# A change to a kernel

A Trainium2 kernel in raw Bass. Each change is traced through the code before it is run; then its result is given, and at the end why.

## The inputs

From the reference program:

~~~python
kernel_name = 'mk_adaln_d2_jaxref_r4_7a7f5b'
~~~

The reference program's inputs, by name, type and shape:

~~~text
L0_attn_query: float32 [4, 512, 512]
L0_attn_key: float32 [2, 512, 512]
L0_attn_value: float32 [2, 512, 512]
L0_attn_Wqkv: float32 [1536, 512]
L0_attn_Wproj: float32 [512, 512]
L0_attn_bproj: float32 [512]
L0_ffn_gate_w: float32 [512, 8]
L0_ffn_w1: float32 [8, 512, 2048]
L0_ffn_b1: float32 [8, 2048]
L0_ffn_w2: float32 [8, 2048, 512]
L0_ffn_b2: float32 [8, 512]
L0_ffn_wd: float32 [8, 512, 32]
L0_ffn_wu: float32 [8, 32, 512]
L0_ffn_sw1: float32 [512, 2048]
L0_ffn_sb1: float32 [2048]
L0_ffn_sw2: float32 [2048, 512]
L0_ffn_sb2: float32 [512]
L0_ffn_swd: float32 [512, 32]
L0_ffn_swu: float32 [32, 512]
L0_c: float32 [4, 512]
L0_wmod: float32 [512, 3072]
L1_ffn_Wr: float32 [512, 8]
L1_ffn_Wg: float32 [8, 512, 352]
L1_ffn_Wu: float32 [8, 512, 352]
L1_ffn_Wd: float32 [8, 352, 512]
L1_c: float32 [4, 512]
L1_wmod: float32 [512, 3072]
~~~

## The kernel

This version passes the check below. Parts that the changes do not touch are left out, as marked.

~~~python
import math
from contextlib import ExitStack
import concourse.bass as bass
from concourse import mybir
F32 = mybir.dt.float32
F32R = mybir.dt.float32r
I32 = mybir.dt.int32
U32 = mybir.dt.uint32
ALU = mybir.AluOpType
ACT = mybir.ActivationFunctionType
AX = mybir.AxisListType
P = 128
B, S, D = 4, 512, 512
T = B * S
NT = T // P
TB = S // P
# ... lines 17 to 21 left out
FC = F // P
# ... lines 23 to 29 left out
SA, CA, GA, SB_, CB, GB = range(6)
def flat(ap):
    return ap.rearrange("p a d -> p (a d)")
def tile_of(buf, index):
    if isinstance(index, int):
        return buf[:, index, :]
    return flat(buf[:, bass.ds(index, 1), :])
# ... lines 37 to 40 left out
EARLY = 2
class Core:
    def __init__(self, nc, stack, ins, out):
# ... lines 44 to 47 left out
        self.eps = self.sb("eps", [P, 1])
        self.early_mean, self.early_rstd = (self.sb(f"early_{n}", [P, EARLY * TB]) for n in ("mean", "rstd"))
# ... lines 50 to 54 left out
        self.dispatch1 = nc.dram_tensor("dispatch1", (E * T + SPARE * P, D), F32, kind="Internal").ap()
# ... lines 56 to 61 left out
    def sem(self, name):
        if name not in self.sems:
            self.sems[name] = self.nc.alloc_semaphore(name)
# ... lines 65 to 73 left out
class Modulation:
    BANKS = 3
# ... lines 76 to 82 left out
        self.rows = k.sb("mod_rows_sb", [P, self.BANKS, D], stack=st)
# ... lines 84 to 145 left out
def project_qkv(k):
    nc, ins = k.nc, k.ins
    GEN = 4
# ... lines 149 to 153 left out
    stats_done, var_done, sd_done, rstd_done, shift_done = (
# ... lines 155 to 167 left out
    G = {u: n for n, u in enumerate(uses)}
    with ExitStack() as st:
# ... lines 170 to 174 left out
        stats = k.sb("ln1_stats", [P, NT, 6], stack=st)
        mean_var = k.sb("ln1_mean_var", [P, NT, 2], stack=st)
        sd, rstd, shift = (k.sb(f"ln1_{s}", [P, NT], stack=st) for s in ("sd", "rstd", "shift"))
# ... lines 178 to 195 left out
        with nc.Block() as block:
# ... lines 197 to 235 left out
            def _(act):
                def center(b):
                    act.wait_ge(var_done, TB * (b + 1))
                    act.activation(sd[:, b * TB:(b + 1) * TB], mean_var[:, b * TB:(b + 1) * TB, 1], ACT.Sqrt,
                                   bias=k.eps[:, 0:1]).then_inc(sd_done, 1)
                    act.wait_ge(shift_done, b + 1)
                    for i in range(TB):
                        t = b * TB + i
                        act.activation(x[:, b % 2, i, :], x[:, b % 2, i, :], ACT.Identity, scale=rstd[:, t:t + 1],
                                       bias=shift[:, t:t + 1]).then_inc(centered, 1)
                def take_h(b, c):
# ... lines 247 to 251 left out
                    scale, bias = cols[:, CA, c, b:b + 1], cols[:, SA, c, b:b + 1]
                    act.activation(hraw[:, c % 2, :], bank(("hT", b, c)), ACT.Identity, scale=scale,
                                   bias=bias).then_inc(raw_done, 1)
                    act.activation(hh[:, b % 2, c, :], bank(("hT", b, c)), ACT.Identity, scale=scale,
                                   bias=bias).then_inc(gen_free[G[("hT", b, c)] % GEN], 1)
# ... lines 257 to 295 left out
            def _(pe):
                def turn(b, c):
                    pe.wait_ge(centered, TB * (b + 1))
                    wait_freed(pe, ("hT", b, c))
                    for i in range(TB):
                        mm = pe.transpose(bank(("hT", b, c))[:, i * P:(i + 1) * P],
                                          x[:, b % 2, i, c * P:(c + 1) * P], k.ident[:, :])
                    mm.then_inc(gen_full[G[("hT", b, c)] % GEN], 1)
# ... lines 304 to 402 left out
def attention0(k, ctx_t, wproj):
# ... lines 404 to 416 left out
    with ExitStack() as st:
# ... lines 418 to 427 left out
        ctx, den = k.ps("a0_ctx", [P, S], st), k.ps("a0_den", [P, S], st)
# ... lines 429 to 433 left out
        with nc.Block() as block:
# ... lines 435 to 493 left out
            def _(pe):
# ... lines 495 to 528 left out
                def count(g, p):
                    pe.wait_ge(summed, 8 * g + 4 * p + 4)
                    if p == 0 and g > 0:
                        pe.wait_ge(den_taken, g)
                    for a in range(4):
                        mm = pe.matmul(den[HN * a:HN * (a + 1), :], ones[:, :], sums[:, p, a, :],
                                       start=(p == 0), stop=(p == 1))
                    mm.then_inc(den_part, 1)
# ... lines 537 to 540 left out
                for g in range(GROUPS):
# ... lines 542 to 548 left out
                    if g > 0:
                        count(g - 1, 1)
# ... lines 551 to 581 left out
                    count(g, 0)
                    weigh(g, 3)
                count(GROUPS - 1, 1)
            @block.scalar
            def _(act):
# ... lines 587 to 591 left out
                def take_ctx(g):
# ... lines 593 to 595 left out
                    act.copy(ctx_raw[:, g % 2, :], ctx[:, :]).then_inc(ctx_taken, 1)
# ... lines 597 to 622 left out
            def _(dve):
# ... lines 624 to 630 left out
                def normalize(g):
# ... lines 632 to 635 left out
                    dve.reciprocal(rec[:, :], den_raw[:, g % 2, :]).then_inc(recip_done, 1)
                    dve.wait_ge(recip_done, g + 1)
                    dve.tensor_tensor(ctx_t[:, g // B, g % B, :], ctx_raw[:, g % 2, :], rec[:, :],
                                      ALU.mult).then_inc(ctx_done, 1)
# ... lines 640 to 655 left out
class NormPass:
    def __init__(self, k, st, name, *which, sems, before=0, early=0, place=None, copies=1):
        self.k, self.which, self.before, self.early, self.copies = k, which, before, early, copies
        place = place or (lambda n, *shape: k.sb(f"{name}_{n}", [P, *shape], stack=st))
        self.gate_loaded, self.mod_loaded = k.sem(f"{sems}_gate_loaded"), k.sem(f"{sems}_mod_loaded")
        self.mod = place("mod", 3, D)
        self.delta = place("delta", TB, D)
        self.delta_ready, self.gated, self.added = (k.sem(f"{sems}_{s}") for s in ("delta_ready", "gated", "added"))
        self.h = place("h", copies * TB, D)
        self.stats = k.sb(f"{name}_stats", [P, TB, 6], stack=st)
        self.mean_var = k.sb(f"{name}_mean_var", [P, TB, 2], stack=st)
        self.sd = k.sb(f"{name}_sd", [P, TB], stack=st)
        self.rstd = k.sb(f"{name}_rstd", [P, TB], stack=st)
        self.bias, self.bias_done = k.sb(f"{name}_bias", [P, TB], stack=st), k.sem(f"{name}_bias_done")
        self.stats_done, self.var_done, self.sd_done, self.rstd_done, self.centered, self.scaled, self.h_ready = (
            k.sem(f"{sems}_{s}") for s in ("stats_done", "var_done", "sd_done", "rstd_done", "centered", "scaled", "h_ready"))
    def count(self, b, tiles=0):
        return TB * (self.before + b) + tiles
    def h_tile(self, b, i):
        return self.h[:, b % self.copies * TB + i, :]
    def count_x(self, b, tiles=0):
        return self.count(b - self.early, tiles)
    def load_gate(self, eng, b):
        eng.wait_ge(self.gated, self.count_x(b))
        eng.dma_start(self.mod[:, 0, :], self.k.mod_tile(*self.which[0], b)).then_inc(self.gate_loaded, 16)
    def load_mod(self, eng, b):
        eng.wait_ge(self.h_ready, self.count(b))
        for n in (1, 2):
            eng.dma_start(self.mod[:, n, :], self.k.mod_tile(*self.which[n], b)).then_inc(self.mod_loaded, 16)
    def wait_gate(self, eng, b):
        eng.wait_ge(self.gate_loaded, 16 * (self.before + b - self.early + 1))
    def wait_mod(self, eng, b):
        eng.wait_ge(self.mod_loaded, 32 * (self.before + b + 1))
    def gate(self, pool, b):
        self.wait_gate(pool, b)
        for i in range(TB):
            pool.wait_ge(self.delta_ready, self.count_x(b, i + 1))
            pool.tensor_tensor(self.delta[:, i, :], self.delta[:, i, :], self.mod[:, 0, :],
                               ALU.mult).then_inc(self.gated, 1)
    def add(self, dve, b):
        for i in range(TB):
            x = tile_of(self.k.x, b * TB + i)
            dve.wait_ge(self.gated, self.count_x(b, i + 1))
            dve.tensor_tensor(x, x, self.delta[:, i, :], ALU.add).then_inc(self.added, 1)
    def statistics(self, dve, b):
        wait_alone(dve, self.added, self.count_x(b, TB), self.k.passed)
        for i in range(TB):
            dve.bn_stats(self.stats[:, i, :], tile_of(self.k.x, b * TB + i)).then_inc(self.stats_done, 1)
        wait_alone(dve, self.stats_done, self.count_x(b, TB), self.k.passed)
        for i in range(TB):
            dve.bn_aggr(self.mean_var[:, i, :], self.stats[:, i, :]).then_inc(self.var_done, 1)
    def root(self, act, b):
        act.wait_ge(self.var_done, self.count_x(b, TB))
        act.activation(self.sd[:, :], self.mean_var[:, :, 1], ACT.Sqrt, bias=self.k.eps[:, 0:1]).then_inc(self.sd_done, 1)
    def columns(self, dve, b):
        dve.wait_ge(self.sd_done, self.before + b - self.early + 1)
        dve.wait_ge(self.centered, self.count(b))
        dve.reciprocal(self.rstd[:, :], self.sd[:, :]).then_inc(self.rstd_done, 1)
        dve.wait_ge(self.rstd_done, self.before + b - self.early + 1)
        dve.scalar_tensor_tensor(out=self.bias[:, :], in0=self.mean_var[:, :, 0], scalar=-1.0, in1=self.rstd[:, :],
                                 op0=ALU.mult, op1=ALU.mult).then_inc(self.bias_done, 1)
    def center_by_columns(self, act, b):
        act.wait_ge(self.bias_done, b + 1)
# ... lines 719 to 744 stand in the diff
            pool.wait_ge(self.centered, self.count(b, i + 1))
            pool.tensor_tensor(self.h_tile(b, i), self.h_tile(b, i), self.mod[:, 1, :], ALU.mult).then_inc(self.scaled, 1)
    def shift(self, dve, b):
        self.wait_mod(dve, b)
        for i in range(TB):
            dve.wait_ge(self.scaled, self.count(b, i + 1))
            dve.tensor_tensor(self.h_tile(b, i), self.h_tile(b, i), self.mod[:, 2, :], ALU.add).then_inc(self.h_ready, 1)
class RouterPass:
    def __init__(self, k, st, name, w_name, norm, logits, before=0, banks=None, place=None):
        self.k, self.norm, self.logits, self.w_name, self.before = k, norm, logits, w_name, before
        self.w_loaded = k.sem(f"{name}_w_loaded")
        place = place or (lambda n, *shape: k.sb(f"{name}_{n}", [P, *shape], stack=st))
        self.w = place("w", KC, E)
        self.h_t = place("h_t", 2, KC, P)
# ... lines 759 to 762 left out
    def count(self, b, tiles=0):
        return TB * (self.before + b) + tiles
    def load(self, eng):
        eng.dma_start(self.w[:, :, :], self.k.ins[self.w_name]).then_inc(self.w_loaded, 16)
    def tensor(self, pe, b):
        pe.wait_ge(self.w_loaded, 16)
        def logits_of(i):
            pe.wait_ge(self.t_taken, self.count(b, i + 1))
            for c in range(KC):
                mm = pe.matmul(self.l_psum[:, i, :], self.h_t[:, i % 2, c, :], self.w[:, c, :],
                               start=(c == 0), stop=(c == KC - 1))
            mm.then_inc(self.tile_routed, 1)
        for i in range(TB):
            pe.wait_ge(self.norm.h_ready, self.norm.count(b, i + 1))
            pe.wait_ge(self.t_taken, self.count(b, max(i - 1, 0)))
            for c in range(KC):
                mm = pe.transpose(self.t_psum[:, i % 2, c, :], self.norm.h_tile(b, i)[:, c * P:(c + 1) * P], self.k.ident[:, :])
            mm.then_inc(self.t_full, 1)
            if i == 0:
                pe.wait_ge(self.logits_taken, self.before + b)
# ... lines 783 to 793 stand in the diff
        dve.wait_ge(self.t_full, self.count(b))
class Routing:
    def __init__(self, k, name, stack):
        self.weight = k.sb(f"{name}_weight", [P, 2, NT], stack=stack)
        self.steps = 0
        self.filled = k.sb(f"{name}_filled", [P, E], I32, stack=stack)
        self.scatter_row = k.sb(f"{name}_scatter_row", [P, 2, NT], U32, stack=stack)
        assert T % P == 0
        self.gather_row = k.sb(f"{name}_gather_row", [P, 2, NT], U32, stack=stack)
class Scatter:
    def __init__(self, k, name, slots, h_rows, routing, dispatch):
        self.slots, self.ring, self.h_rows, self.routing, self.dispatch = slots, len(slots), h_rows, routing, dispatch
        self.loaded = [k.sem(f"{name}_loaded{i}") for i in range(self.ring)]
        self.scattered = [k.sem(f"{name}_done{i}") for i in range(self.ring)]
# ... lines 808 to 823 left out
def project_and_experts0(k, ctx_t, wproj, logits, routing):
# ... lines 825 to 840 left out
    early_first, early_second, early_sum, early_gated, early_added = (
        sem(f"early_{n}") for n in ("first", "second", "sum", "gated", "added"))
    zeros_ready, rows_cleared = sem("zeros_ready"), sem("rows_cleared")
    early_stats, early_var, early_sd = (sem(f"early_{n}") for n in ("stats", "var", "sd"))
# ... lines 845 to 854 left out
    with ExitStack() as st:
# ... lines 856 to 862 left out
        bias = sb("bproj", [P, D])
# ... lines 864 to 879 left out
        router = RouterPass(k, st, "r0", "gate_w", norm, logits, banks=(
# ... lines 881 to 898 left out
        FIRST, LAST = SHARED_FIRST, B + E - 1
        def region(rows, v, tiles):
            shared, experts = rows
# ... lines 902 to 938 left out
        with nc.Block() as block:
            @block.sync
            def _(sp):
# ... lines 942 to 977 left out
                def clear_rows(v):
                    sp.wait_ge(zeros_ready, 1)
                    rows = k.dispatch1[0:E * T, :].rearrange("(r p n) d -> r p n d", r=E, p=P)[bass.ds(v - FIRST, 1)]
# ... lines 981 to 983 left out
                def load_early():
                    sp.wait_ge(router.logits_taken, B)
                    sp.wait_ge(xt_full, KC * (LAST + 1))
                    sp.wait_ge(y_stored, 16 * EARLY)
                    for b in range(EARLY):
                        sp.dma_start(norm.mod[:, b, :], k.mod_tile(0, GB, b)).then_inc(early_gates, 16)
# ... lines 990 to 994 left out
                sp.dma_start(bias[:, :], ins["bproj"].broadcast_to([P, D])).then_inc(proj_loaded, 16)
# ... lines 996 to 1003 left out
                for b in range(B):
                    if b + 1 < B:
                        norm.load_gate(sp, b + 1)
                    for i in range(TB):
                        sp.wait_ge(norm.h_ready, norm.count(b, i + 1))
# ... lines 1009 to 1021 left out
            def _(pool):
# ... lines 1023 to 1032 left out
                def gate(t):
                    if t == 0:
                        pool.wait_ge(early_gates, 16 * EARLY)
                    pool.wait_ge(early_sum, t + 1)
                    delta = norm.delta[:, t % TB, :]
                    pool.tensor_tensor(delta, delta, norm.mod[:, t // TB, :], ALU.mult).then_inc(early_gated, 1)
                def body(v, w, tiles, after):
                    for c in range(FC):
# ... lines 1041 to 1043 left out
                        pool.tensor_tensor(w2l[:, c % 2, :], w2_raw[:, c // GROUP % 2, c % GROUP, :],
                                           w2h[:, c % 2, :].bitcast(F32), ALU.subtract).then_inc(w2_split, 1)
# ... lines 1046 to 1073 left out
            def _(pe):
                def turn(v, tiles, c, first=False):
                    before = splits(v)
                    if c == 0:
                        pe.wait_ge(x_loaded, 16 * v + 16)
                        if first:
                            pe.wait_ge(router.t_taken, TB)
                    elif c in (None, 1):
                        if not first:
                            pe.wait_ge(gelu_done, 2 * STEPS * v)
                    else:
                        pe.wait_ge(xt_split, before + c - 1)
                    if c is None:
                        for n in range(KC):
                            mm = pe.transpose(hb[:, 0, n * P:(n + 1) * P], x_raw[:, 4, n * P:(n + 1) * P], k.ident[:, :])
                        mm.then_inc(xt5_full, 1)
                    else:
                        for t in range(4):
                            mm = pe.transpose(hb[:, 2 - c % 2, t * P:(t + 1) * P],
                                              x_raw[:, t, c * P:(c + 1) * P], k.ident[:, :])
                        mm.then_inc(xt_full, 1)
                def body(v, w, tiles, after):
# ... lines 1096 to 1116 left out
                    def output(a, parity, used, turns={}, last=False):
                        if parity is None:
                            pe.wait_ge(y_taken, v)
                            if isinstance(v, int) and v == 0:
                                pe.wait_ge(norm.delta_ready, NT)
# ... lines 1122 to 1182 left out
                def count():
                    pe.wait_ge(tables, 5)
                    pe.wait_ge(onehot_done, 2)
                    pe.wait_ge(router.logits_taken, B)
                    pe.matmul(cp[:, 0, :], earlier[:, :], onehot.rearrange("p k e t -> p (k e t)"), start=True, stop=True)
                    pe.matmul(cp[:, 1, :], ones[:, :], onehot.rearrange("p k e t -> p (k e t)"), start=True,
                              stop=True).then_inc(counted, 1)
# ... lines 1190 to 1204 left out
            def _(act):
# ... lines 1206 to 1223 left out
                def body(v, w, tiles, after):
                    def take(a, dst, width, bias, used):
                        parts = halves(used)
                        for i, (n, rows) in enumerate(parts):
                            wait_alone(act, h_full, 2 * (STEPS * v + a + 1) + i + 1 - len(parts), k.passed)
                            act.activation(dst[:, rows], hb[0:width, i, 0:n], ACT.Gelu,
                                           bias=bias).then_inc(gelu_done, 2 // len(parts))
                    def step(i, n, used):
# ... lines 1232 to 1237 left out
                        bias = b1[:, w * FC + c:w * FC + c + 1] if isinstance(w * FC + c, int) else \
                            b1[:, bass.ds(w * FC + c, 1)]
                        take(c + 1, g_raw[:, (n + 1) % 2, :], P, bias, used)
                    def steps(used):
# ... lines 1242 to 1255 left out
                        if isinstance(v, int) and v == LAST:
# ... lines 1257 to 1261 left out
                            act.activation(early_sds[:, :], early_mean_var[:, :, 1], ACT.Sqrt,
                                           bias=k.eps[:, 0:1]).then_inc(early_sd, 1)
# ... lines 1264 to 1277 left out
                    for t in range(tiles):
                        last = act.copy(y_sb[:, t, :], y[:, t, :])
# ... lines 1280 to 1294 left out
            def _(dve):
# ... lines 1296 to 1374 left out
                def choices():
# ... lines 1376 to 1380 left out
                    for t in range(NT):
                        last = dve.max(best[:, t, :], logits[:, t, :])
# ... lines 1383 to 1386 left out
                    for t in range(NT):
                        last = dve.max_index(index[:, t, :], best[:, t, :], logits[:, t, :])
# ... lines 1389 to 1397 left out
                def rows():
                    dve.wait_ge(counted, 1)
                    dve.wait_ge(tables, 5)
                    step(dve.tensor_copy(line(total), cp[:, 1, :]))
                    step(dve.tensor_tensor_scan(line(incl), running.rearrange("p a t -> p (a t)"), line(total), 0.0,
                                                ALU.mult, ALU.add))
                    yield
                    step(dve.tensor_tensor(ket(place), ket(incl), ket(total), ALU.subtract))
                    step(dve.tensor_tensor(line(place), line(place), cp[:, 0, :], ALU.add))
                    yield
                    step(dve.tensor_tensor(ket(prod), ket(onehot), ket(place), ALU.mult))
                    for c in range(2):
                        step(dve.tensor_reduce(pos[:, c, :], prod[:, c, :, :].rearrange("p e t -> p t e"), AX.X, ALU.add))
                    yield
                    n_first, n_second = incl[:, 0, :, NT - 1], incl[:, 1, :, NT - 1]
                    step(dve.tensor_copy(base[:, 0, :], iotas_f[:, E:2 * E]))
                    step(dve.tensor_scalar(counts[:, 0, :], n_first, float(CAP), None, ALU.min))
                    step(dve.tensor_tensor(base[:, 1, :], base[:, 0, :], counts[:, 0, :], ALU.add))
                    yield
                    step(dve.tensor_scalar(counts[:, 1, :], n_second, float(CAP), None, ALU.min))
                    step(dve.tensor_tensor(routing.filled[:, :], counts[:, 0, :], counts[:, 1, :], ALU.add))
                    step(dve.tensor_tensor(ket(prod), ket(onehot),
                                           base.rearrange("p k (e a) -> p (k e) a", a=1).broadcast_to([P, 2 * E, NT]),
                                           ALU.mult))
                    yield
                    for c in range(2):
                        step(dve.tensor_reduce(row[:, c, :], prod[:, c, :, :].rearrange("p e t -> p t e"), AX.X, ALU.add))
                    step(dve.tensor_tensor(row[:, :, :], row[:, :, :], pos[:, :, :], ALU.add))
                    yield
                    step(dve.tensor_scalar(keep[:, :, :], pos[:, :, :], float(CAP), None, ALU.is_lt))
                    for c in range(2):
                        step(dve.tensor_tensor(routing.weight[:, c, :], best[:, :, c], keep[:, c, :], ALU.mult))
                    yield
                    step(dve.tensor_tensor(pos[:, :, :], row[:, :, :], keep[:, :, :], ALU.mult))
                    step(dve.tensor_copy(routing.gather_row[:, :, :], pos[:, :, :]))
                    yield
                    step(dve.tensor_scalar(keep[:, :, :], keep[:, :, :], -HUGE, HUGE, ALU.mult, ALU.add))
                    step(dve.tensor_tensor(row[:, :, :], row[:, :, :], keep[:, :, :], ALU.add))
                    dve.tensor_copy(routing.scatter_row[:, :, :], row[:, :, :]).then_inc(rows_done, 1)
                chosen, placed = choices(), rows()
                def early_sums(t):
                    delta = norm.delta[:, t % TB, :]
# ... lines 1440 to 1453 left out
                def beside(v, a):
                    if v == 1 and a == 0:
                        dve.memset(bias[:, :], 0.0).then_inc(zeros_ready, 1)
# ... lines 1457 to 1496 left out
class Combine:
    def __init__(self, k, place, routing, source, norm, shared):
        self.k, self.routing, self.source, self.norm, self.shared = k, routing, source, norm, shared
        self.rows = place("rows", 2, TB, D)
# ... lines 1501 to 1504 left out
    def load_shared(self, eng, b):
        eng.wait_ge(self.norm.delta_ready, self.norm.count_x(b))
# ... lines 1507 to 1509 left out
    def gather(self, pool, b):
        pool.wait_ge(self.norm.delta_ready, self.norm.count_x(b))
# ... lines 1512 to 1519 left out
    def first_products(self, act, b):
        act.wait_ge(self.norm.added, self.norm.count_x(b))
        act.wait_ge(self.gathered[0], 16 * TB * (b - self.norm.early + 1))
# ... lines 1523 to 1525 left out
    def sum(self, dve, b):
        delta = self.norm.delta
        dve.wait_ge(self.gathered[1], 16 * TB * (b - self.norm.early + 1))
        for i in range(TB):
            dve.wait_ge(self.first, TB * (b - self.norm.early) + i + 1)
            dve.scalar_tensor_tensor(out=delta[:, i, :], in0=self.rows[:, 1, i, :], scalar=self.weight(1, b, i),
                                     in1=delta[:, i, :], op0=ALU.mult, op1=ALU.add).then_inc(self.second, 1)
        dve.wait_ge(self.shared_loaded, 16 * (b - self.norm.early + 1))
        for i in range(TB):
            dve.wait_ge(self.second, TB * (b - self.norm.early) + i + 1)
            dve.scalar_tensor_tensor(out=delta[:, i, :], in0=self.shared_rows[:, i, :], scalar=0.2,
                                     in1=delta[:, i, :], op0=ALU.mult, op1=ALU.add
                                     ).then_inc(self.norm.delta_ready, 1)
class Routing1:
# ... lines 1540 to 1583 left out
    def subtract_top(self, dve, b, router):
        dve.wait_ge(router.logits_taken, router.before + b + 1)
        top = self.stat[:, 0, :]
        self.step(dve, dve.tensor_reduce(top, self.of(b), AX.X, ALU.max))
        dve.tensor_tensor(self.of(b), self.of(b), top.rearrange("p (t a) -> p t a", a=1).broadcast_to([P, TB, E]),
                          ALU.subtract).then_inc(self.exp_in, 1)
# ... lines 1590 to 1592 left out
    def choose(self, dve, b):
        dve.wait_ge(self.exp_out, b + 1)
        for t in range(TB):
            last = dve.max(self.best[:, t, :], self.of(b)[:, t, :])
        self.step(dve, last)
        for t in range(TB):
            last = dve.max_index(self.index[:, t, :], self.best[:, t, :], self.of(b)[:, t, :])
# ... lines 1600 to 1611 left out
    def count(self, pe, b):
        if b == 0:
            pe.wait_ge(self.consts, 5)
        pe.wait_ge(self.onehot_done, 2 * (b + 1))
        pe.wait_ge(self.rows_done, b)
        pe.matmul(self.psum[:, 0, :], self.earlier[:, :], self.onehot.rearrange("p e k t -> p (e k t)"), start=True, stop=True)
        pe.matmul(self.psum[:, 1, :], self.ones[:, :], self.onehot.rearrange("p e k t -> p (e k t)"), start=True,
                  stop=True).then_inc(self.counted, 1)
    def rows(self, dve, b):
        def line(ap):
            return ap.rearrange("p e k t -> p (e k t)")
        def places(ap):
            return ap.rearrange("p e k t -> p e (k t)")
        dve.wait_ge(self.counted, b + 1)
        if b == 0:
            dve.wait_ge(self.consts, 5)
        step = self.step
        step(dve, dve.tensor_copy(line(self.total), self.psum[:, 1, :]))
        step(dve, dve.tensor_tensor_scan(line(self.incl), self.running.rearrange("p e n -> p (e n)"), line(self.total),
                                         0.0, ALU.mult, ALU.add))
        step(dve, dve.tensor_tensor(places(self.rows_of), places(self.incl), places(self.total), ALU.subtract))
        step(dve, dve.tensor_tensor(line(self.rows_of), line(self.rows_of), self.psum[:, 0, :], ALU.add))
        step(dve, dve.tensor_tensor(places(self.rows_of), places(self.rows_of),
                                    self.base.rearrange("p (e a) -> p e a", a=1).broadcast_to([P, E, self.PLACES]), ALU.add))
        step(dve, dve.tensor_tensor(places(self.rows_of), places(self.rows_of), places(self.onehot), ALU.mult))
        step(dve, dve.tensor_reduce(self.row.rearrange("p k t -> p (k t)"),
                                    self.rows_of.rearrange("p e k t -> p (k t) e"), AX.X, ALU.add))
        dve.tensor_copy(self.routing.gather_row[:, :, b * TB:(b + 1) * TB], self.row[:, :, :]).then_inc(self.rows_done, 1)
        step(dve, dve.tensor_tensor(self.base[:, :], self.base[:, :], self.incl[:, :, 1, TB - 1], ALU.add))
    def scatter(self, pool, b, norm):
        pool.wait_ge(self.rows_done, b + 1)
        for i in range(TB):
            for c in range(2):
                pool.indirect_dma_start(
                    out=self.k.dispatch1,
                    out_offset=bass.IndirectOffsetOnAxis(ap=self.routing.gather_row[:, c, b * TB + i:b * TB + i + 1], axis=0),
                    in_=norm.h_tile(b, i), in_offset=None, bounds_check=self.k.dispatch1.shape[0] - 1, oob_is_err=False,
                ).then_inc(self.scattered[b % 2], 16)
    def wait_scattered(self, eng, b):
        eng.wait_ge(self.scattered[b % 2], 32 * TB * (b // 2 + 1))
    def tiles(self, dve, sb, tile_expert, weights):
# ... lines 1653 to 1657 left out
        step(dve, dve.tensor_tensor(counts[:, 0, :], self.base[:, :], self.iotas_f[:, E:2 * E], ALU.subtract))
# ... lines 1659 to 1661 left out
        step(dve, dve.tensor_tensor_scan(starts[:, 1:], self.ones[:, 0:E], counts[:, 1, :], 0.0, ALU.mult, ALU.add))
# ... lines 1663 to 1668 left out
        step(dve, dve.tensor_scalar(tile_expert[:, 1, :], te[:, :], float(weights.FIRST + 1), float(weights.all_loaded),
                                    ALU.is_ge, ALU.mult))
        step(dve, dve.tensor_tensor(cmp[:, :, :], cmp[:, :, :], all_starts, ALU.mult))
        step(dve, dve.tensor_reduce(starts_at[:, :], cmp[:, :, :], AX.X, ALU.max))
        step(dve, dve.tensor_tensor(starts_at[:, :], number, starts_at[:, :], ALU.subtract))
        step(dve, dve.tensor_scalar(te[:, :], te[:, :], float(NT), float(-NT), ALU.mult, ALU.add))
        step(dve, dve.tensor_tensor(tile_expert[:, 2, :], te[:, :], starts_at[:, :], ALU.add))
def attention1_and_routing(k, routing, logits, weights, tile_expert):
# ... lines 1677 to 1679 left out
    BANKS = 4
    full = [sem(f"full{i}") for i in range(BANKS)]
    free = [sem(f"free{i}") for i in range(BANKS)]
    max_done, negated, inv_done, prob_done = sem("max_done"), sem("negated"), sem("inv_done"), sem("prob_done")
    exp_ready = sem("exp_ready")
    KINDS = ("hT", "scores", "probT", "ctx")
    with ExitStack() as st:
# ... lines 1687 to 1691 left out
        norm1 = NormPass(k, st, "n1", (0, GB), (1, CA), (1, SA), sems="norm_a", before=B, early=EARLY, place=place_of("n1"))
        norm2 = NormPass(k, st, "n2", (1, GA), (1, CB), (1, SB_), sems="norm_b", place=place_of("n2"), copies=2)
        combine = Combine(k, place_of("c0"), routing, k.expert_out, norm1,
                          shared=k.shared_out.rearrange("(r q) d -> r q d", q=S))
        router = RouterPass(k, st, "r1", "wr", norm2, logits, before=B, place=place_of("r1"))
        route = Routing1(k, st, routing, logits)
# ... lines 1698 to 1704 left out
        h = norm1.h
        def turn(kind, b):
            return 4 * b + KINDS.index(kind)
        def wait_full(eng, kind, n, b):
            eng.wait_ge(full[n], turn(kind, b) + 1)
        def wait_free(pe, kind, n, b):
            pe.wait_ge(free[n], turn(kind, b))
        def wait_taken(pe, kind, b):
            for n in range(4):
                pe.wait_ge(free[n], turn(kind, b) + 1)
        with nc.Block() as block:
            @block.sync
            def _(sp):
                norm1.load_mod(sp, 0)
                norm2.load_gate(sp, 0)
                norm2.load_mod(sp, 0)
                router.load(sp)
                combine.load_shared(sp, EARLY)
                norm1.load_gate(sp, EARLY)
                weights.load_first(sp)
                for b in range(B):
                    last = b == B - 1
                    if not last:
                        norm1.load_mod(sp, b + 1)
                        norm2.load_gate(sp, b + 1)
                    if EARLY < b + 2 < B:
                        norm1.load_gate(sp, b + 2)
                        combine.load_shared(sp, b + 2)
                    if not last:
                        norm2.load_mod(sp, b + 1)
            @block.gpsimd
            def _(pool):
                combine.gather(pool, EARLY)
                route.tables(pool)
                for b in range(B):
                    if EARLY <= b + 1 < B:
                        norm1.gate(pool, b + 1)
                    if EARLY < b + 2 < B:
                        combine.gather(pool, b + 2)
                    if b > 0:
                        route.scatter(pool, b - 1, norm2)
                route.scatter(pool, B - 1, norm2)
                for b in (B - 2, B - 1):
                    route.wait_scattered(pool, b)
            @block.tensor
            def _(pe):
                def turn_and_score(b):
                    def turn_one(c, i):
                        return pe.transpose(ps[:, c, i * P:(i + 1) * P], h[:, i, c * P:(c + 1) * P], k.ident[:, :])
                    if b == 0:
                        for i in range(TB):
                            pe.wait_ge(norm1.h_ready, norm1.count(b, i + 1))
# ... lines 1757 to 1760 left out
                    else:
                        pe.wait_ge(norm1.h_ready, norm1.count(b, TB))
# ... lines 1763 to 1767 left out
                    for n in range(KC):
# ... lines 1769 to 1771 left out
                                           start=(i == 0), stop=(i == TB - 1))
                        mm.then_inc(full[n], 1)
                        if n == 2 and b >= 2:
                            route.count(pe, b - 2)
                def body(b, last):
                    pe.wait_ge(prob_done, KC * b + KC)
                    for c in range(KC):
                        wait_free(pe, "probT", c, b)
                        for n in range(KC):
                            mm = pe.transpose(ps[:, c, n * P:(n + 1) * P], prob[:, n, c * P:(c + 1) * P], k.ident[:, :])
                        mm.then_inc(full[c], 1)
                    wait_taken(pe, "probT", b)
                    for i in range(TB):
                        for c in range(KC):
# ... lines 1786 to 1795 stand in the diff
                    body(b, b == B - 1)
                route.count(pe, B - 1)
            @block.scalar
            def _(act):
                def take_turned(b):
                    for c in range(KC):
                        wait_full(act, "hT", c, b)
                        act.copy(h_t[:, c, :], ps[:, c, :]).then_inc(free[c], 1)
                def exponentials(b):
                    for n in range(KC):
                        act.wait_ge(negated, KC * b + n + 1)
                        act.activation(prob[:, n, :], ps[:, n, :], ACT.Exp, bias=neg[:, n:n + 1],
                                       accum_out=total[:, n:n + 1]).then_inc(free[n], 1)
                take_turned(0)
                exponentials(0)
                for b in range(B):
                    last = b == B - 1
                    if not last and b + 1 >= EARLY:
                        combine.first_products(act, b + 1)
                    for c in range(KC):
                        wait_full(act, "probT", c, b)
                        act.copy(prob_t[:, c, :], ps[:, c, :]).then_inc(free[c], 1)
                    if b > 0:
                        route.exponentials(act, b - 1)
                    if not last:
# ... lines 1821 to 1832 stand in the diff
                norm1.modulate(dve, 0)
                route.begin(dve)
                def body(b, last):
                    for n in range(KC):
                        wait_full(dve, "scores", n, b)
                        dve.tensor_reduce(mx[:, n:n + 1], ps[:, n, :], AX.X, ALU.max).then_inc(max_done, 1)
                        dve.wait_ge(max_done, KC * b + n + 1)
                        dve.tensor_scalar(neg[:, n:n + 1], mx[:, n:n + 1], -1.0, None, ALU.mult).then_inc(negated, 1)
                    for n in range(KC):
                        dve.wait_ge(free[n], turn("scores", b) + 1)
                    dve.reciprocal(inv[:, :], total[:, :]).then_inc(inv_done, 1)
                    dve.wait_ge(inv_done, b + 1)
                    for n in range(KC):
                        dve.tensor_scalar(prob[:, n, :], prob[:, n, :], inv[:, n:n + 1], None,
                                          ALU.mult).then_inc(prob_done, 1)
                    def gate(tiles):
                        for i in tiles:
                            wait_full(dve, "ctx", i, b)
                            dve.tensor_tensor(norm2.delta[:, i, :], ps[:, i, :], norm2.mod[:, 0, :], ALU.mult
                                              ).then_inc(free[i], 1)
                    whole = EARLY <= b + 1 < B
                    if whole:
                        combine.sum(dve, b + 1)
                    if b > 0:
                        route.subtract_top(dve, b - 1, router)
                    if last:
                        route.choose(dve, b - 1)
                    if whole:
# ... lines 1861 to 1871 stand in the diff
                    dve.sem_inc(norm2.delta_ready, TB)
# ... lines 1873 to 1886 stand in the diff
                route.choose(dve, B - 1)
                route.rows(dve, B - 1)
                route.tiles(dve, lambda n, shape, dtype=F32: k.sb(f"rt1_{n}", shape, dtype, stack=st), tile_expert, weights)
class Experts1Weights:
    FULL, REST = INNER // P, INNER % P
    FIRST = 1
    def __init__(self, k, st):
        self.k = k
        self.gate_up_loaded, self.down_loaded = k.sem("e1_gate_up_loaded"), k.sem("e1_down_loaded")
        self.others_loaded = k.sem("e1_others_loaded")
        self.all_loaded = 16 * (E - self.FIRST)
        self.down = k.sb("e1_wd", [P, E * self.FULL, D], stack=st)
        self.down_rest = k.sb("e1_wd_rest", [self.REST, E, D], stack=st)
    def load_down(self, eng):
# ... lines 1901 to 1912 left out
    def load_others(self, eng, experts):
        for e in experts:
            rows = slice(e * KC * 2, (e + 1) * KC * 2)
            eng.dma_start(self.gate_up[:, rows, :], self.k.ins["wgu"][:, rows, :]).then_inc(self.others_loaded, 16)
def experts1(k, weights, tile_expert):
# ... lines 1918 to 1923 left out
    xt_full, xt_taken, g_full, u_full, silu_done, h_ready = (
        sem("xt_full"), sem("xt_taken"), sem("g_full"), sem("u_full"), sem("silu_done"), sem("h_ready"))
    ht_full, ht_taken, y_full, y_taken = sem("ht_full"), sem("ht_taken"), sem("y_full"), sem("y_taken")
    with ExitStack() as st:
# ... lines 1928 to 1938 left out
        py = k.ps("e1_y_psum", [P, D], st)
        def rows(eng, buf, q, p):
            at = eng.value_load(tile_expert[0:1, 2, bass.ds(2 * q + p, 1)], min_val=0, max_val=E * NT + SPARE - 1)
            return buf.rearrange("(t p) d -> t p d", p=P)[bass.ds(at, 1)].rearrange("a p d -> (a p) d")
        def after(q, p):
            return (q, 1) if p == 0 else (q + 1, 0)
        def before(q, p):
# ... lines 1946 to 1955 left out
        with nc.Block() as block:
            @block.sync
            def _(sp):
                def load(q, p, first=False):
                    if not first:
                        sp.wait_ge(xt_full, 2 * q + p - 1)
                    sp.dma_start(x[:, p, :], rows(sp, k.dispatch1, q, p)).then_inc(x_in[p], 16)
# ... lines 1963 to 1974 left out
            def _(pool):
                def store(q, p):
                    pool.wait_ge(y_taken, 2 * q + p + 1)
                    pool.dma_start(rows(pool, k.dispatch1, q, p), y_sb[:, p, :]).then_inc(x_out[p], 16)
# ... lines 1979 to 1985 left out
            def _(pe):
# ... lines 1987 to 2006 left out
                def turn_h(q, p):
                    t = 2 * q + p
                    pe.wait_ge(h_ready, t + 1)
# ... lines 2010 to 2024 left out
                def step(q, p, first, last):
# ... lines 2026 to 2028 left out
                    if not first:
                        pe.wait_ge(h_ready, t - 1)
                    product(q, p, 0, e, g_full)
                    if not first:
                        turn_h(*before(q, p))
                    if not last:
                        turn_x(*after(q, p))
                    product(q, p, 1, e, u_full)
                    if not first:
                        down(*before(q, p), expert(*before(q, p)))
# ... lines 2039 to 2043 left out
            def _(act):
# ... lines 2045 to 2053 left out
                def step(q, p, first, last):
                    t = 2 * q + p
                    act.wait_ge(g_full, t + 1)
                    if not first:
                        act.wait_ge(h_ready, t - 1)
# ... lines 2059 to 2068 left out
            def _(dve):
# ... lines 2070 to 2075 left out
                def step(q, p, first, last):
# ... lines 2077 to 2083 left out
                    dve.tensor_tensor(h[:, p, :], g[:, p, :], pgu[:, 2 * p + 1, 0:INNER], ALU.mult).then_inc(h_ready, 1)
                loop(dve, step)
                take_h(*LAST)
def combine_to_output(k, routing):
    nc = k.nc
    gathered = [k.sem(f"out_gathered{i}") for i in range(B)]
    first, second, gated, added = (
        k.sem("out_first"), k.sem("out_second"), k.sem("norm_b_gated"), k.sem("norm_b_added"))
    gates_loaded, stored = k.sem("out_gates_loaded"), k.sem("out_stored")
    with ExitStack() as st:
        gates = k.sb("out_gates", [P, B, D], stack=st)
        rows = k.sb("out_rows", [P, B, 2, TB, D], stack=st)
        delta = k.sb("out_delta", [P, 2, TB, D], stack=st)
        def weight(c, t):
            return routing.weight[:, c, t:t + 1]
        with nc.Block() as block:
            @block.sync
            def _(sp):
                for b in range(B):
                    sp.dma_start(gates[:, b, :], k.mod_tile(1, GB, b)).then_inc(gates_loaded, 16)
                for b in range(B):
                    sp.wait_ge(added, NT + TB * (b + 1))
# ... lines 2106 to 2119 left out
            def _(act):
                for b in range(B):
                    act.wait_ge(gathered[b], 16 * 2 * TB)
                    if b >= 2:
                        act.wait_ge(added, NT + TB * (b - 1))
# ... lines 2125 to 2128 left out
            def _(dve):
                dve.wait_ge(gates_loaded, 16 * B)
                for b in range(B):
                    d = delta[:, b % 2]
                    for i in range(TB):
                        t = b * TB + i
                        dve.wait_ge(first, t + 1)
                        dve.scalar_tensor_tensor(out=d[:, i, :], in0=rows[:, b, 1, i, :], scalar=weight(1, t),
                                                 in1=d[:, i, :], op0=ALU.mult, op1=ALU.add).then_inc(second, 1)
                    for i in range(TB):
                        dve.wait_ge(second, b * TB + i + 1)
                        dve.tensor_tensor(d[:, i, :], d[:, i, :], gates[:, b, :], ALU.mult).then_inc(gated, 1)
                    for i in range(TB):
                        t = b * TB + i
                        dve.wait_ge(gated, NT + t + 1)
                        dve.tensor_tensor(k.x[:, t, :], k.x[:, t, :], d[:, i, :], ALU.add).then_inc(added, 1)
# ... lines 2145 to 2213 left out
~~~

## The check

Each version is built for the chip and then run in the instruction-level simulator with its race detector on. The run must end, and the outputs must be finite and agree with the reference within bounds. A version can fail by a data race, a semaphore race, a deadlock, NaN or inf, wrong values, a read of memory that it has not written, or a refusal by the build. The simulator fills memory that was never written with NaN and refuses most reads of bytes that still belong to an earlier tile.

## Change 1, to the kernel above

~~~diff
--- before.py
+++ after.py
@@ -719,26 +719,46 @@
         for i in range(TB):
             act.activation(self.h_tile(b, i), tile_of(self.k.x, b * TB + i), ACT.Identity, scale=self.rstd[:, i:i + 1],
                            bias=self.bias[:, i:i + 1]).then_inc(self.centered, 1)
+    def first_pass(self, dve, b, i):
+        t = b * TB + i
+        mean = self.k.early_mean[:, t:t + 1] if b < self.early else self.mean_var[:, i, 0:1]
+        if b >= self.early:
+            dve.wait_ge(self.var_done, self.count_x(b, i + 1))
+        dve.scalar_tensor_tensor(out=self.h_tile(b, i), in0=tile_of(self.k.x, t), scalar=mean,
+                                 in1=self.mod[:, 1, :], op0=ALU.subtract, op1=ALU.mult).then_inc(self.scaled, 1)
+    def second_pass(self, dve, b, i):
+        t = b * TB + i
+        rstd = self.k.early_rstd[:, t:t + 1] if b < self.early else self.rstd[:, i:i + 1]
+        dve.wait_ge(self.scaled, self.count(b, i + 1))
+        dve.scalar_tensor_tensor(out=self.h_tile(b, i), in0=self.h_tile(b, i), scalar=rstd, in1=self.mod[:, 2, :],
+                                 op0=ALU.mult, op1=ALU.add).then_inc(self.h_ready, 1)
     def modulate(self, dve, b):
         self.wait_mod(dve, b)
-        early = b < self.early
         for i in range(TB):
-            t = b * TB + i
-            mean = self.k.early_mean[:, t:t + 1] if early else self.mean_var[:, i, 0:1]
-            if not early:
-                dve.wait_ge(self.var_done, self.count_x(b, i + 1))
-            dve.scalar_tensor_tensor(out=self.h_tile(b, i), in0=tile_of(self.k.x, t), scalar=mean,
-                                     in1=self.mod[:, 1, :], op0=ALU.subtract, op1=ALU.mult).then_inc(self.scaled, 1)
-        if not early:
+            self.first_pass(dve, b, i)
+        if b >= self.early:
             dve.wait_ge(self.sd_done, self.before + b - self.early + 1)
             dve.reciprocal(self.rstd[:, :], self.sd[:, :]).then_inc(self.rstd_done, 1)
             dve.wait_ge(self.rstd_done, self.before + b - self.early + 1)
         for i in range(TB):
-            t = b * TB + i
-            rstd = self.k.early_rstd[:, t:t + 1] if early else self.rstd[:, i:i + 1]
-            dve.wait_ge(self.scaled, self.count(b, i + 1))
-            dve.scalar_tensor_tensor(out=self.h_tile(b, i), in0=self.h_tile(b, i), scalar=rstd, in1=self.mod[:, 2, :],
-                                     op0=ALU.mult, op1=ALU.add).then_inc(self.h_ready, 1)
+            self.second_pass(dve, b, i)
+    def root_of(self, act, b, i):
+        act.wait_ge(self.var_done, self.count_x(b, i + 1))
+        act.activation(self.sd[:, i:i + 1], self.mean_var[:, i, 1:2], ACT.Sqrt, bias=self.k.eps[:, 0:1]).then_inc(self.sd_done, 1)
+    def begin_tile(self, dve, b, i):
+        x = tile_of(self.k.x, b * TB + i)
+        dve.tensor_tensor(x, x, self.delta[:, i, :], ALU.add).then_inc(self.added, 1)
+        dve.wait_ge(self.added, self.count_x(b, i + 1))
+        dve.bn_stats(self.stats[:, i, :], x).then_inc(self.stats_done, 1)
+        dve.wait_ge(self.stats_done, self.count_x(b, i + 1))
+        dve.bn_aggr(self.mean_var[:, i, :], self.stats[:, i, :]).then_inc(self.var_done, 1)
+        self.first_pass(dve, b, i)
+    def end_tile(self, dve, b, i):
+        roots = self.before + b - self.early + i + 1
+        dve.wait_ge(self.sd_done, roots)
+        dve.reciprocal(self.rstd[:, i:i + 1], self.sd[:, i:i + 1]).then_inc(self.rstd_done, 1)
+        dve.wait_ge(self.rstd_done, roots)
+        self.second_pass(dve, b, i)
     def scale(self, pool, b):
         self.wait_mod(pool, b)
         for i in range(TB):
@@ -783,11 +803,13 @@
             else:
                 logits_of(i - 1)
         logits_of(TB - 1)
-    def scalar(self, act, b):
-        for i in range(TB):
+    def scalar(self, act, b, tiles=range(TB)):
+        for i in tiles:
             act.wait_ge(self.t_full, self.count(b, i + 1))
             act.wait_ge(self.tile_routed, self.count(b, max(i - 1, 0)))
             act.copy(self.h_t[:, i % 2, :, :], self.t_psum[:, i % 2, :, :]).then_inc(self.t_taken, 1)
+        if TB - 1 not in tiles:
+            return
         act.wait_ge(self.tile_routed, self.count(b, TB))
         act.copy(self.logits[:, bass.ds(b * TB, TB), :], self.l_psum[:, :, :]).then_inc(self.logits_taken, 1)
     def wait_h_free(self, dve, b):
@@ -1786,10 +1808,10 @@
                             mm = pe.matmul(ps[:, i, :], h_t[:, c, i * P:(i + 1) * P], prob_t[:, c, :],
                                            start=(c == 0), stop=(c == KC - 1))
                         mm.then_inc(full[i], 1)
+                        if last and i == 0:
+                            route.count(pe, b - 1)
                     if not last:
                         turn_and_score(b + 1)
-                    else:
-                        route.count(pe, b - 1)
                     router.tensor(pe, b)
                 turn_and_score(0)
                 for b in range(B):
@@ -1821,12 +1843,17 @@
                         if b + 1 >= EARLY:
                             norm1.root(act, b + 1)
                         take_turned(b + 1)
-                    norm2.root(act, b)
                     if not last:
+                        norm2.root(act, b)
                         exponentials(b + 1)
+                        router.scalar(act, b)
                     else:
+                        for i in range(TB - 1):
+                            norm2.root_of(act, b, i)
+                        router.scalar(act, b, (0, 1))
+                        norm2.root_of(act, b, TB - 1)
                         act.activation(dummy[:, :], k.eps[:, :], ACT.Exp).then_inc(exp_ready, 1)
-                    router.scalar(act, b)
+                        router.scalar(act, b, (2, 3))
                 route.exponentials(act, B - 1)
             @block.vector
             def _(dve):
@@ -1861,11 +1888,12 @@
                         norm1.add(dve, b + 1)
                     dve.wait_ge(norm2.added, norm2.count(b))
                     norm2.wait_gate(dve, b)
+                    if last:
+                        return last_tiles(b, gate)
                     gate((0, 1))
                     if whole:
                         norm1.statistics(dve, b + 1)
-                    if not last:
-                        norm1.modulate(dve, b + 1)
+                    norm1.modulate(dve, b + 1)
                     gate((2, 3))
                     for i in range(TB):
                         dve.wait_ge(free[i], turn("ctx", b) + 1)
@@ -1873,14 +1901,28 @@
                     dve.sem_inc(norm2.gated, TB)
                     norm2.add(dve, b)
                     norm2.statistics(dve, b)
-                    if b > 0 and not last:
+                    if b > 0:
                         route.choose(dve, b - 1)
                     if b >= 2:
-                        router.wait_h_free(dve, b - 1)
-                        route.wait_scattered(dve, b - 2)
+                        wait_place(b)
                     norm2.modulate(dve, b)
                     if b > 0:
                         route.rows(dve, b - 1)
+                def wait_place(b):
+                    router.wait_h_free(dve, b - 1)
+                    route.wait_scattered(dve, b - 2)
+                def last_tiles(b, gate):
+                    wait_place(b)
+                    norm2.wait_mod(dve, b)
+                    for i in range(TB):
+                        gate((i,))
+                        dve.wait_ge(free[i], turn("ctx", b) + 1)
+                        norm2.begin_tile(dve, b, i)
+                        if i == 0:
+                            route.rows(dve, b - 1)
+                        else:
+                            norm2.end_tile(dve, b, i - 1)
+                    norm2.end_tile(dve, b, TB - 1)
                 for b in range(B):
                     body(b, b == B - 1)
                 route.subtract_top(dve, B - 1, router)
~~~

### Trace

1. The hunks, in order.
   - NormPass: `modulate` is split into `first_pass` and `second_pass`. New are `root_of`, `begin_tile` and `end_tile`, on `sd`, `rstd`, `stats`, `mean_var`, `h`, `x`, `delta` and the norm's semaphores.
   - RouterPass: `scalar` takes a `tiles` list, with an early return.
   - PE: `route.count(pe, b - 1)` of the last batch moves in after the ctx matmuls of `i == 0`.
   - ACT: the last batch issues four `root_of` calls around two partial `router.scalar` calls.
   - DVE `body`: for `last`, `return last_tiles(b, gate)` stands before the gating.
   - DVE tail: `wait_place` and `last_tiles` are new. Conditions on `last` go away below the return.

2. The `modulate` split. For b below 3, norm2 has `early=0`: first pass for i = 0..3, then `sd_done` at b+1, reciprocal, `rstd_done` at b+1, then second pass. norm1 takes the early path for b below 2. Waits and operands are the old ones, so nothing changes here.

3. Do the per-tile counts match for norm2, with before=0, early=0? Batches 0..2 leave `sd_done` = 3 and `rstd_done` = 3, one each. For b=3, `root_of` adds one per tile, giving 4, 5, 6, 7, and `roots = 0 + 3 - 0 + i + 1` waits for 4..7. `added`, `stats_done` and `var_done` stand at 12 and rise to 13..16, which is `count_x(3, i + 1)`. `scaled` and `h_ready` likewise reach 13..16. All are monotone and have a single incrementing engine, so they agree.

4. Is the data of `begin_tile(3, i)` ordered? `gate((i,))` writes `delta[:, i, :]` and increments `free[i]`; `dve.wait_ge(free[i], turn("ctx", b) + 1)` then holds the add. The add on x is awaited through `added`, `bn_stats` through `stats_done`, and `bn_aggr` through the `var_done` wait inside `first_pass`. The Trainium skill's VectorE page says a same-engine read after write needs a semaphore, and each such pair has one. `end_tile` waits `sd_done`, `rstd_done` and `scaled` before its reads. The gate's PSUM read of bank i waits `full[i]`, whose increment follows the last matmul into that bank. Closed.

5. Are `h` and `mod` free for b=3? `wait_place(3)` calls `wait_h_free(dve, 2)`, which waits `t_full` at 8, and `wait_scattered(dve, 1)`. Slot 3 % 2 = 1 last held batch 1, whose transposes and scatters those waits cover. `wait_mod` needs 128; the SP loads for b=3 wait `h_ready` = 12, reached at the end of batch 2. `wait_gate(3)` needs 64; its load waits `gated` at 12, which three `sem_inc` of 4 reach. No stall here.

6. Can ACT and DVE lock each other in the last batch? DVE issues begin 0, rows, begin 1, end 0, begin 2, end 1, begin 3, end 2, end 3. ACT issues roots 0, 1, 2, scalar tiles 0 and 1, root 3, scalar tiles 2 and 3.
   - Ends 0..2 need only roots 0..2, already issued.
   - Scalar tile 1 needs `t_full` = 14, from end 1, and `tile_routed` = 12.
   - Root 3 then lets end 3 run, and tile 3 follows.
   - `route.rows(dve, 2)` needs `counted` = 3. PE issues that count after the ctx matmuls of bank 0, waiting `onehot_done` = 6, which `route.choose(dve, 2)` raises earlier on DVE. That choose waits `exp_out` = 3, from `route.exponentials(act, 2)`, issued before the roots.

   No cycle within this stage.

7. `router.scalar` with (0, 1) returns early because 3 is not in it; with (2, 3) it copies the logits once, after `tile_routed` = 16. `logits_taken` rises once per batch, as before.

8. The waits and increments that the early return skips. Below the return stand `gate((0, 1))`, `gate((2, 3))`, four `free` waits, `dve.sem_inc(norm2.delta_ready, TB)`, `dve.sem_inc(norm2.gated, TB)`, `norm2.add`, statistics, `wait_place`, modulate and rows. `last_tiles` replaces the gates, adds, statistics, modulation and rows. It contains no `sem_inc`, and neither do `begin_tile` or `end_tile`. Does anything need those two counts?
   - `delta_ready` of norm2 ends at 12 instead of 16. No printed line waits on that norm's count afterwards.
   - `gated` of norm2 ends at 12 instead of 16. Pool runs only `norm1.gate`, so the DVE `sem_inc` is norm2's only source of it in this stage.

9. Who waits on that semaphore later? norm2 is built with `sems="norm_b"`, so its semaphore is `k.sem("norm_b_gated")`. `combine_to_output` takes the same name, and `if name not in self.sems` makes it the same semaphore. Its DVE code for b=0 runs four multiplies with `.then_inc(gated, 1)`, then `dve.wait_ge(gated, NT + t + 1)` with t=0 and NT = 2048/128 = 16, so 17.
   - Before the change: 16 + 4 = 20, and waits 17..20 pass.
   - After the change: 12 + 4 = 16, and the wait for 17 never passes.

   The next increments of `gated` belong to b=1, behind this wait on the same DVE stream. Could the left-out lines supply one? The printed DVE block of this stage is complete, and the old thresholds fit exactly 16 carried over from the earlier stage; a clear in between would have hung the old code too. `added` by contrast reaches 16 through `begin_tile`, so its thresholds still hold.

10. Other places, briefly. `root_of` reads `mean_var[:, i, 1:2]` and writes one `sd` column, SBUF operands legal for ScalarE. No new buffer is allocated, so space does not grow.

11. Weighing. The last-batch pipeline is ordered and its own counts agree, so no race or wrong value appears before the final stage. The missing `sem_inc(norm2.gated, TB)` leaves VectorE one short, at 16 against 17, in `combine_to_output` on every schedule. SP's store then waits on `added` for ever. The forecast is a deadlock.

Verdict before the run: it deadlocks (chance of passing: 3 in 100).

### Result

The version deadlocked.

~~~text
DeadlockException: Deadlock detected!
simulate(): machine quiescent with 21 timeline(s) still parked — deadlock:
  core 0 I-15286: parked on SemWait { wait: SyncWait { sync_type: semaphore, id: 123, ant_name: Some("norm_b_added"), wait_mode: sem_ge_imm, wait_value: Some(20), wait_reg: None }, receive_overhead_ns: 0 }
  core 0 I-15406: parked on SemWait { wait: SyncWait { sync_type: semaphore, id: 123, ant_name: Some("norm_b_added"), wait_mode: sem_ge_imm, wait_value: Some(20), wait_reg: None }, receive_overhead_ns: 8 }
  core 0 I-15436: parked on SemWait { wait: SyncWait { sync_type: semaphore, id: 122, ant_name: Some("norm_b_gated"), wait_mode: sem_ge_imm, wait_value: Some(17), wait_reg: None }, receive_overhead_ns: 7 }
[cut]
~~~

## Trying a fix

Step 9 found this fault. DVE's wait for `norm_b_gated` at 17 stays parked because `return last_tiles(b, gate)` skips `sem_inc(norm2.gated, TB)`. The two `norm_b_added` waits for 20 fit SP's store and ACT's b = 2 wait. The skipped `delta_ready` increment is restored too. The message is cut.

~~~diff
--- before.py
+++ after.py
@@ -1923,4 +1923,6 @@
                         else:
                             norm2.end_tile(dve, b, i - 1)
+                    dve.sem_inc(norm2.delta_ready, TB)
+                    dve.sem_inc(norm2.gated, TB)
                     norm2.end_tile(dve, b, TB - 1)
                 for b in range(B):
~~~

Both increments come after all four `free[i]` waits of the last batch, and `norm_b_gated` leaves the stage at 16. The first multiply of `combine_to_output` then brings 17, and its adds lift `norm_b_added` to 20. No printed wait inside the stage needs either increment earlier, and no buffer is added. The run had already reached the last stage, so the remaining risk is a wrong value or a race there that the deadlock hid, which seems small. Chance of passing: 90 in 100.

The patched version passed the check.

The run confirms that the two restored increments cure the fault: `combine_to_output` completes and the outputs agree. It does not show what the `delta_ready` line is worth alone, since no run tested it by itself and no printed line waits on that count later. The per-tile order of the last batch stays whole and no wait is added, so nothing is given up. The patched version was not run on a chip.

## Why change 1 failed

The deciding rule comes from the code: a threshold counts a semaphore's increments across stages, whichever norm object or stage raised them. Before the change `dve.sem_inc(norm2.gated, TB)` ran for every batch, the last one included, and that protected the thresholds of the final stage.

A chip would hang too, since the Trainium skill's page on debugging hangs lists unsatisfiable semaphore waits as a cause; not run.

The trace in hindsight. The forecast was right, by the true cause. Steps 8 and 9 decided it, and their 12, 16 and 17 recount correctly.

Three steps give wrong counts, because `router` is built with `before=B`, so its `count` is 4 * (4 + b) plus tiles:
- Step 5, "waits `t_full` at 8": `wait_h_free(dve, 2)` waits for 24.
- Step 6, "`t_full` = 14" and "`tile_routed` = 12": the values are 30 and 28.
- Step 7, "`tile_routed` = 16": it is 32.

The findings of those steps do not change. Step 9's doubt about a left-out increment is settled by the message: 17 was never reached. The patched version's pass shows that in the simulator the new tile order of steps 4 to 6 does not stall.

To carry over. When an early return or a new branch replaces the tail of a loop body, list every increment below it, attached or bare, and check that the new path still brings each semaphore to the counts that later waits need, in the same stage and in later stages that take the same semaphore by name.
